# A change to a kernel

A Trainium2 kernel in raw Bass. Each change is traced through the code before it is run; then its result is given, and at the end why.

## The inputs

From the reference program:

~~~python
kernel_name = 'mk_cond_resid_d2_seqx_r2_b19722'
_drawn_inputs = setup_inputs
def setup_inputs(seed: int=0):
    np.random.seed(seed)
    _w = jnp.asarray
    def _rec_inputs():
        import jax
        import jax.numpy as jnp
        _rk = jax.random.key(seed)
        x = -0.000125 + 0.9999 * jax.random.normal(jax.random.fold_in(_rk, 1), (8, 512, 2048), jnp.float32)
        _lenS = 512 - jax.random.randint(jax.random.fold_in(_rk, 7), (8,), 0, max(1, 512 // 4) + 1, jnp.int32)
        _lenS2 = 512 - jax.random.randint(jax.random.fold_in(_rk, 8), (8,), 0, max(1, 512 // 4) + 1, jnp.int32)
        itok_B_3_7 = jax.random.randint(jax.random.fold_in(_rk, 11), (8,), 3, 8, jnp.int32)
        itok_B_0_23 = jax.random.randint(jax.random.fold_in(_rk, 12), (8,), 0, 24, jnp.int32)
        return (x, itok_B_3_7, itok_B_0_23)
    x, itok_B_3_7, itok_B_0_23 = _rec_inputs()
    def _L0_cond_setup():
        import jax, jax.numpy as jnp
        import numpy as np
        MAX_LORAS, OUT, IN = (8, 2048, 2048)
        B, S = (4, 1024)
        key = jax.random.key(seed)
        k1, k2, k3 = jax.random.split(key, 3)
        x = jax.random.normal(k1, (B, S, IN), dtype=jnp.float32)
        weight = jax.random.normal(k2, (MAX_LORAS, OUT, IN), dtype=jnp.float32) * 0.02
        adapter_ids = jax.random.randint(k3, (B,), 0, MAX_LORAS, dtype=jnp.int32)
        return {'x': x, 'weight': weight, 'adapter_ids': adapter_ids}
    _L0_cond_all = _L0_cond_setup()
    _L0_cond_in = {k: v for k, v in _L0_cond_all.items() if k in ('weight',)}
    del _L0_cond_all
    def _L1_cond_setup():
        import jax, jax.numpy as jnp
        import numpy as np
        R = 16
        ALPHA = 32
        SCALING = ALPHA / R
        SLOTS = 32
        IN_F = 2048
        OUT_F = 2048
        B, T = (8, 512)
        key = jax.random.key(seed)
        k1, k2, k3, k4, k5, k6 = jax.random.split(key, 6)
        x = jax.random.normal(k1, (B, T, IN_F), dtype=jnp.float32)
        adapter_mapping = jax.random.randint(k2, (B,), 0, SLOTS, dtype=jnp.int32)
        W = jax.random.normal(k3, (OUT_F, IN_F), dtype=jnp.float32) * 0.02
        b = jax.random.normal(k4, (OUT_F,), dtype=jnp.float32) * 0.02
        lora_As = jax.random.normal(k5, (SLOTS, IN_F, R), dtype=jnp.float32) * 0.02
        lora_Bs = jax.random.normal(k6, (SLOTS, R, OUT_F), dtype=jnp.float32) * 0.02
        return {'x': x, 'adapter_mapping': adapter_mapping, 'W': W, 'b': b, 'lora_As': lora_As, 'lora_Bs': lora_Bs}
    _L1_cond_all = _L1_cond_setup()
    _L1_cond_in = {k: v for k, v in _L1_cond_all.items() if k in ('W', 'b', 'lora_As', 'lora_Bs')}
    del _L1_cond_all
    return {'x': x, 'itok_B_3_7': itok_B_3_7, 'itok_B_0_23': itok_B_0_23, 'L0_cond_weight': _L0_cond_in['weight'], 'L1_cond_W': _L1_cond_in['W'], 'L1_cond_b': _L1_cond_in['b'], 'L1_cond_lora_As': _L1_cond_in['lora_As'], 'L1_cond_lora_Bs': _L1_cond_in['lora_Bs']}
def setup_inputs(seed=0):
    import zlib
    import numpy as np
    out = dict(_drawn_inputs(seed))
    spreads = {}
    factors = {'L1_cond_b': 5.385}
    for name, (base, spread) in spreads.items():
        noise = np.random.default_rng([zlib.crc32(name.encode()), seed]).standard_normal(out[name].shape)
        drawn = base * np.exp(spread * noise) if base else spread * noise
        out[name] = jnp.asarray(drawn.astype(out[name].dtype))
    for name, factor in factors.items():
        out[name] = (out[name] * factor).astype(out[name].dtype)
    return out
~~~

## The kernel

This version passes the check below. Parts that the changes do not touch are left out, as marked.

~~~python
from contextlib import ExitStack
import concourse.bass as bass
from concourse import mybir
P = 128
F32 = mybir.dt.float32
F32R = mybir.dt.float32r
I32 = mybir.dt.int32
ALU = mybir.AluOpType
ACT = mybir.ActivationFunctionType
LORA_SCALING = 32.0 / 16.0
A_SUM = [(2, 0, ALU.subtract), (0, 3, ALU.add), (2, 3, ALU.add), (0, None, None), (0, 1, ALU.add), (3, None, None),
         (1, 3, ALU.subtract)]
S6, S7, S1, S3, S4 = range(5)
B_SUM = [S6, S1, None, S3, None, S4, S7]
B_PLAIN = [None, None, 0, None, 3, None, None]
INTO = [((3, 1),), ((0, 1), (3, 1)), ((2, 1), (3, -1)), ((1, 1), (3, 1)), ((0, -1), (1, 1)), ((0, -1), (2, -1)),
        ((0, 1),)]
FIRST = [1, 3, 2, 0]
LAST = [6, 4, 5, 3]
BEGINS = [(S1, S4, S6), (S3,), (S7,), ()]
ADDS = [(), (S6,), (), (S1, S7)]
SUBTRACTS = [(), (), (S4,), (S3,)]
INNER = 7
IN_X = [True, False, True, False, True, True, False]
BEGIN = [True, True, False, False, False, False, True]
INNER_INTO = [0, 3, 1, 1, 3, 2, 0]
INNER_FIRST = [0, 2, 5, 1]
INNER_LAST = [6, 3, 5, 4]
PLACE = [0, 0, 0, 3, 1, 0, 2]
BANK_BEFORE = [2, 2, 2, 2, 2, 1, 3]
HAS_SUM = [False, True, True, False, True, True, False]
LOW_RANK = {(0, 4): 0, (0, 5): 4, (1, 4): 8, (1, 5): 12, (2, 0): 16, (2, 4): 20, (2, 5): 24, (3, 0): 28,
            (3, 4): 32, (3, 5): 36, (4, 0): 40, (4, 4): 44, (4, 5): 48, (5, 0): 52, (5, 5): 56, (6, 0): 60}
LOW_RANK_OF = [(3, 0), (1, 0), (1, 1), (3, 1), (0, 0), (2, 0), (2, 1), (0, 1)]
def build(nc, xT, ids0, ids1, w0T, w1T, bias, lora_a, lora_b, yT):
    NB, XC, _, KX, TOK = xT.shape
    ADAPTERS, NT, _, KT, _ = w0T.shape
    SLOTS, _, _, R = lora_a.shape
    HALF = KT // 2
    PARTS = 2
    NG = P // (2 * R)
    TILES = NB * NT
    Q = NT // 4
    OUTER = len(A_SUM)
    PER_GROUP = OUTER * INNER
    SEQ = (NB // 4) * PER_GROUP
    UNITS = OUTER * Q
    WL = 5
    BM = 7
    SPLITS = 2
    LOW = 4 * Q * 4
    XS = XC + 1
    def scratch(name, shape):
        return nc.dram_tensor(name, shape, F32, kind="Internal").ap()
    x1s = scratch("x1s", (NB, NT, P, TOK))
    xss = scratch("xss", (NB // 4, 5, 2, HALF, P, TOK))
    w1s = scratch("w1s", (PER_GROUP, Q, P, Q, P))
    hs = scratch("hs", (NB, P, TOK))
    bs = scratch("bs", (NB, 2, P, HALF * P))
    def x1_writes(n):
        quad = n % NT // HALF * 2 + n // NT % 4 // 2
        return 1 + len(BEGINS[quad] + ADDS[quad] + SUBTRACTS[quad])
    def x1_stores(n):
        return sum(x1_writes(i) for i in range(n % 2, n + 1, 2))
    def x_rows(b, c):
        place = (b * XC + c + XC - 1) % XS
        return slice(place * KX, (place + 1) * KX)
    def xc_sums(until):
        return sum(HAS_SUM[s % INNER] for s in range(until))
    def low_rank_tile(s):
        outer, j = divmod(s, INNER)
        first = LOW_RANK.get((outer % OUTER, j))
        return None if first is None else outer // OUTER * LOW + first
    def low_rank_place(i):
        group, e = divmod(i, LOW)
        quad, right = LOW_RANK_OF[e // HALF]
        row, m = divmod(e % HALF, Q)
        return group * 4 + quad % 2 * 2 + right, quad // 2 * HALF + e % HALF, quad, row * 2 + right, m
    with ExitStack() as ctx:
        def sem(name):
            return ctx.enter_context(nc.semaphore(name))
        bias_sb = ctx.enter_context(nc.sbuf_tensor("bias_sb", [P, NT], F32))
        ids_sb = ctx.enter_context(nc.sbuf_tensor("ids_sb", [1, 2, NB], I32))
        banks = [ctx.enter_context(nc.psum_tensor(f"bank{i}", [P, TOK], F32)) for i in range(8)]
        with ExitStack() as first:
            def sb1(name, shape, dt=F32):
                return first.enter_context(nc.sbuf_tensor(name, shape, dt))
# ... lines 88 to 107 left out
        with ExitStack() as second:
            def sb2(name, shape, dt=F32):
                return second.enter_context(nc.sbuf_tensor(name, shape, dt))
# ... lines 111 to 126 left out
        bank_y, bank_x = banks[0:4], banks[4:8]
# ... lines 128 to 139 left out
        tile_done = sem("tile_done")
# ... lines 141 to 144 left out
        x1_stored = [sem(f"x1_stored{s}") for s in range(2)]
# ... lines 146 to 155 left out
        h_stored = sem("h_stored")
        b_stored = sem("b_stored")
# ... lines 158 to 160 left out
        xq_loaded = [sem(f"xq_loaded{i}") for i in range(4)]
        wl_loaded = [sem(f"wl_loaded{i}") for i in range(WL)]
        wl_hi_done = sem("wl_hi_done")
        wl_ready = sem("wl_ready")
        hm_loaded = [sem(f"hm_loaded{i}") for i in range(2)]
        bm_loaded = [sem(f"bm_loaded{i}") for i in range(BM)]
        low_rank_done = sem("low_rank_done")
        low_rank_added = sem("low_rank_added")
        c_loaded = [[sem(f"c_loaded{q}_{i}") for i in range(4)] for q in range(4)]
        y0_last = sem("y0_last")
        y0_last2 = sem("y0_last2")
        y_stored = [[sem(f"y_stored{q}_{i}") for i in range(4)] for q in range(4)]
        term_done = sem("term_done")
        xc_hi_done = sem("xc_hi_done")
        xc_ready = sem("xc_ready")
        acc_done = sem("acc_done")
        acc_free = sem("acc_free")
        def w_parts(n):
            return 2 * PARTS if n == 0 else PARTS
        def w_ks(n, part):
            size = KT // w_parts(n)
            return slice(part * size, (part + 1) * size)
        def w_count(n, part):
            return (n + 1) * PARTS + part + 1 if n > 0 else part + 1
        def w_total(n):
            return (n + 1) * PARTS if n > 0 else 0
        def unit_quads(u):
            return [quad for quad in A_SUM[u // Q][:2] if quad is not None]
        def q_sum_count(u, step):
            return sum(len(unit_quads(i)) - 1 + 4 for i in range(u)) + (step > 0) * (len(unit_quads(u)) - 1) + (
                0, 0, 2, 3, 4)[step]
        def q_load_count(u, buf):
            return sum((v + i) % 3 == buf for v in range(u + 1) for i in range(len(unit_quads(v))))
        def piece(u, which):
            return q_raw[u % 3][:, which // 2, which % 2 * Q:(which % 2 + 1) * Q]
        def place_of(group, quad, i):
            return group * 4 + quad % 2 * 2 + i % 2, quad // 2 * HALF + i // 2 * Q
        C_LOADS = {4: (3, 3), 7: (3, 1), 11: (3, 2), 14: (0, 0), 16: (0, 3), 19: (0, 1), 22: (0, 2),
                   25: (1, 0), 28: (1, 2), 31: (1, 1), 34: (1, 3), 37: (2, 0), 40: (2, 2), 43: (2, 1), 46: (2, 3)}
        q_store = [[(0, 0), (6, 1), (5, 3)], [(1, 3), (4, 2)], [(2, 0)], [(3, 1)]]
        Q_STORES = [3, 5, 6, 7]
        block = ctx.enter_context(nc.Block())
        @block.sync
        def _(sp):
            def load_x_first(c):
                sp.dma_start(x_raw[:, x_rows(0, c)], xT[0, c]).then_inc(x_first[c], 16)
# ... lines 207 to 210 left out
            for b in range(NB):
                adapter = sp.value_load(ids_sb[0:1, 0, b:b + 1], min_val=0, max_val=ADAPTERS - 1)
                for t in range(NT):
# ... lines 214 to 217 left out
                    for part in range(w_parts(n)):
                        ks = w_ks(n, part)
                        sp.dma_start(w_raw[s][:, ks], w0T[bass.ds(adapter, 1), t, :, ks]
                                     .rearrange("a p k o -> (a p) k o")
                                     ).then_inc(w_first[part] if n == 0 else w_loaded[s][part], 16)
                        if n == 0:
                            for c in ((), (2, 3), (4,), (5, 6, 7))[part]:
# ... lines 225 to 227 left out
                        sp.dma_start(bias_sb[:], bias).then_inc(bias_loaded, 16)
            def load_bm(i):
                b, o = low_rank_place(i)[0:2]
                sp.dma_start(bm[i % BM][:].bitcast(F32), bs[b, o // HALF, :, o % HALF * P:(o % HALF + 1) * P]
                             ).then_inc(bm_loaded[i % BM], 16)
            def load_hm(i):
                place = i // NT % 2
                sp.dma_start(hm[place][:].bitcast(F32), hs[low_rank_place(i)[0]]).then_inc(hm_loaded[place], 16)
            sp.wait_ge(q_stored, UNITS * INNER * 16)
            sp.wait_ge(x1_sum, TILES - NT + KX)
            for s in range(SEQ):
                for m in range(Q):
                    n = s * Q + m
                    if n >= WL:
                        sp.wait_ge(acc_done, n - WL + 1)
                    sp.dma_start(wl[n % WL][:, 1].bitcast(F32), w1s[s % PER_GROUP, m]).then_inc(wl_loaded[n % WL], 16)
                    if n == 2 * WL:
                        sp.wait_ge(b_stored, NB * 2 * 16)
                        for i in range(BM):
                            load_bm(i)
                        load_hm(0)
                        load_hm(NT)
                    old = low_rank_tile((n - WL) // Q) if n >= WL else None
                    if old is not None:
                        i = old + (n - WL) % Q
                        sp.wait_ge(low_rank_done, i + 1)
                        if i + BM < 2 * LOW:
                            load_bm(i + BM)
                        if (i + 1) % NT == 0 and i + 1 + NT < 2 * LOW:
                            sp.wait_ge(h_stored, NB * 16)
                            load_hm(i + 1 + NT)
            b, t = place_of(SEQ // PER_GROUP - 1, 0, INNER_INTO[INNER - 1])
            for m in range(1, Q, 2):
                sp.wait_ge(acc_free, (SEQ - 1) * Q + m + 1)
                sp.dma_start(yT[b, t + m], c0[:, INNER_INTO[INNER - 1], m]).then_inc(y0_last, 16)
            sp.wait_ge(y0_last, Q // 2 * 16)
        @block.gpsimd
        def _(pool):
            def load_x(b, c):
                pool.dma_start(x_raw[:, x_rows(b, c)], xT[b, c]).then_inc(x_loaded[c], 16)
            def load_a(b):
                slot = pool.value_load(ids_sb[0:1, 1, b:b + 1], min_val=0, max_val=SLOTS - 1)
                pool.dma_start(a_raw[:], lora_a[bass.ds(slot, 1)]
                               .rearrange("s p k r -> (s p) k r")).then_inc(a_loaded, 16)
            def load_b(b, half):
                if 2 * b + half > 0:
                    pool.wait_ge(b_ready, 2 * b + half)
                slot = pool.value_load(ids_sb[0:1, 1, b:b + 1], min_val=0, max_val=SLOTS - 1)
                for copy in range(P // R):
                    pool.dma_start(b_raw[copy * R:(copy + 1) * R, :],
                                   lora_b[bass.ds(slot, 1), :, half * HALF * P:(half + 1) * HALF * P]
                                   .rearrange("s r n -> (s r) n")).then_inc(b_loaded, 16)
            def store_b(b, half):
                pool.wait_ge(b_ready, 2 * b + half + 1)
                pool.dma_start(bs[b, half], b_mix[:].bitcast(F32)).then_inc(b_stored, 16)
            def store_h(b):
                pool.wait_ge(h_ready, (b + 1) * (NG // 2))
                pool.dma_start(hs[b], h_mix[:].bitcast(F32)).then_inc(h_stored, 16)
            def load_q(u):
                for i, quad in enumerate(unit_quads(u)):
                    buf = (u + i) % 3
                    for row in range(2):
                        tile = quad // 2 * HALF + row * Q + u % Q
                        ks = slice(quad % 2 * HALF, quad % 2 * HALF + HALF)
                        pool.dma_start(q_raw[buf][:, row], w1T[tile, :, ks]).then_inc(q_loaded[buf], 16)
            def store_q(u, step):
                if step == 0:
                    pool.wait_ge(q_loaded[u % 3], q_load_count(u, u % 3) * 2 * 16)
                pool.wait_ge(q_added, q_sum_count(u, step + 1))
                for j, which in q_store[step]:
                    pool.dma_start(w1s[u // Q * INNER + j, u % Q], piece(u, which)).then_inc(q_stored, 16)
            def load_xq(outer, q):
                group, o = divmod(outer, OUTER)
                row, right = q // 2 * Q, q % 2
                if B_SUM[o] is None:
                    source = x1s[group * 4 + B_PLAIN[o] % 2 * 2 + right,
                                 B_PLAIN[o] // 2 * HALF + row:B_PLAIN[o] // 2 * HALF + row + Q]
                else:
                    source = xss[group, B_SUM[o], right, row:row + Q]
                pool.dma_start(xq[q][:], source.rearrange("t p n -> p t n")).then_inc(xq_loaded[q], 16)
            def load_c(group, quad, i):
                b, t = place_of(group, quad, i)
                pool.dma_start(c_sum[quad][:, i], x1s[b, t:t + Q].rearrange("t p n -> p t n")
                               ).then_inc(c_loaded[quad][i], 16)
            def wl_lo(n):
                pool.wait_ge(wl_hi_done, n + 1)
                w = wl[n % WL]
                pool.tensor_tensor(w[:, 1], w[:, 1].bitcast(F32), w[:, 0].bitcast(F32), ALU.subtract
                                   ).then_inc(wl_ready, 1)
            pool.wait_ge(ids1_loaded, 16)
# ... lines 318 to 322 left out
            for b in range(NB):
                for t in range(NT):
                    n = b * NT + t
                    s = n % 2
                    quad = t // HALF * 2 + b % 4 // 2
                    pool.wait_ge(x1_sum, n + 1)
                    pool.dma_start(x1s[b, t], x1_raw[s][:]).then_inc(x1_stored[s], 16)
                    for i in BEGINS[quad]:
                        pool.dma_start(xss[b // 4, i, b % 2, t % HALF], x1_raw[s][:]).then_inc(x1_stored[s], 16)
                    for i in ADDS[quad]:
                        pool.dma_start(xss[b // 4, i, b % 2, t % HALF], x1_raw[s][:],
                                       accum_op=ALU.add).then_inc(x1_stored[s], 16)
                    for i in SUBTRACTS[quad]:
                        negatives += 1
                        pool.wait_ge(x1_neg_done, negatives)
                        pool.dma_start(xss[b // 4, i, b % 2, t % HALF], x1_neg[s][:],
                                       accum_op=ALU.add).then_inc(x1_stored[s], 16)
                    if t % KX == KX - 1:
                        next_b, next_c = divmod(b * XC + t // KX + XS, XC)
# ... lines 342 to 352 left out
                    if n < UNITS * 4:
                        u, step = divmod(n, 4)
                        store_q(u, step)
                        if step == 1 and u + 1 < UNITS:
                            pool.wait_ge(q_stored, u * INNER * 16)
                            load_q(u + 1)
                    if n == TILES - 11:
                        pool.wait_ge(q_stored, UNITS * INNER * 16)
                        load_xq(0, 0)
                    if n == TILES - 3:
                        pool.wait_ge(w_ready, w_total(TILES))
                        load_xq(0, 1)
                        load_xq(0, 3)
                    if n == TILES - 2:
                        pool.wait_ge(tile_done, TILES - 1)
                        load_xq(0, 2)
                        for i in range(3):
                            wl_lo(i)
            pool.wait_ge(tile_done, TILES)
            load_c(0, 3, 0)
            for n in range(3, SEQ * Q + 13):
                if n < SEQ * Q:
                    wl_lo(n)
                s, step = divmod(n - 4, Q)
                outer, j = divmod(s, INNER)
                if step == 3 and s >= 0:
                    if outer < SEQ // INNER - 1 and j in (3, 4, 5):
                        pool.wait_ge(xc_ready, (s + 2) * SPLITS)
                        for q in ((1, 3), (0,), (2,))[j - 3]:
                            load_xq(outer + 1, q)
                if n == 10:
                    store_h(NB - 1)
                if n == 17:
                    pool.wait_ge(h_stored, NB * 16)
                    pool.wait_ge(b_stored, NB * 2 * 16)
                    for i in range(2):
                        pool.wait_ge(x1_stored[i], x1_stores(TILES - 2 + i) * 16)
                if n in C_LOADS:
                    load_c(0, *C_LOADS[n])
                if step == 1 and s >= 1:
                    for done, load in ((s - 1, False), (s - 3, True)):
                        if not 0 <= done < SEQ:
                            continue
                        done_outer, done_j = divmod(done, INNER)
                        group, o = divmod(done_outer, OUTER)
                        i = INNER_INTO[done_j]
                        for quad, _ in INTO[o]:
                            if LAST[quad] == o and INNER_LAST[i] == done_j:
                                b, t = place_of(group, quad, i)
                                if load and group == 0:
                                    pool.wait_ge(y_stored[quad][i], 16)
                                    load_c(1, quad, i)
                                if not load and done < SEQ - 1:
                                    pool.wait_ge(acc_free, (done + 1) * Q)
                                    pool.dma_start(yT[b, t:t + Q].rearrange("t p n -> p t n"), c_sum[quad][:, i]
                                                   ).then_inc(y_stored[quad][i], 16)
            for quad in range(4):
                for i in range(4):
                    last = LAST[quad] == OUTER - 1 and INNER_LAST[i] == INNER - 1
                    pool.wait_ge(y_stored[quad][i], (1 if last else 2) * 16)
        @block.scalar
        def _(act):
            def w_hi_part(n, part):
                s = n % 2
                if n == 0:
                    act.wait_ge(w_first[part], 16)
                else:
                    act.wait_ge(w_loaded[s][part], (n + 1) // 2 * 16)
                ks = w_ks(n, part)
                act.activation(w_hi[s][:, ks], w_raw[s][:, ks], ACT.Copy).then_inc(w_hi_done, 1)
            def x_hi_part(b, c):
                if b == 0:
                    act.wait_ge(x_first[c], 16)
                else:
                    act.wait_ge(x_loaded[c], b * 16)
                act.activation(x_hi[:, c * KX:(c + 1) * KX, :], x_raw[:, x_rows(b, c), :],
                               ACT.Copy).then_inc(x_hi_done, 1)
            def a_hi(b):
                act.wait_ge(a_loaded, (b + 1) * 16)
                for g in range(NG):
                    act.activation(a_mix[:, :, g, 0:R], a_raw[:], ACT.Copy).then_inc(a_hi_done, 1)
            def h_hi(b):
                act.wait_ge(h_done, b + 1)
                if b > 0:
                    act.wait_ge(h_stored, b * 16)
                act.activation(h_mix[:], h_sum[:], ACT.Copy).then_inc(h_hi_done, 1)
            def b_hi(b, half):
                act.wait_ge(b_loaded, (2 * b + half + 1) * 16 * (P // R))
                if b + half > 0:
                    act.wait_ge(b_stored, (2 * b + half) * 16)
                act.activation(b_mix[:], b_raw[:], ACT.Copy, scale=LORA_SCALING).then_inc(b_hi_done, 1)
            def x1_hi_part(n):
                s = n % 2
# ... lines 446 to 456 left out
            def wl_hi(n):
                act.wait_ge(wl_loaded[n % WL], (n // WL + 1) * 16)
                if n >= WL:
                    act.wait_ge(acc_done, n - WL + 1)
                act.activation(wl[n % WL][:, 0], wl[n % WL][:, 1].bitcast(F32), ACT.Copy).then_inc(wl_hi_done, 1)
            def xc_hi(s, h):
                ks = slice(h * (Q // SPLITS), (h + 1) * (Q // SPLITS))
                place = PLACE[s % INNER]
                if s >= 2:
                    act.wait_ge(acc_done, (s - 1) * Q)
                if HAS_SUM[s % INNER]:
                    act.wait_ge(term_done, xc_sums(s) * SPLITS + h + 1)
                else:
                    act.wait_ge(xq_loaded[place], (s // INNER + 1) * 16)
                act.activation(xc[s % 2][:, 0, ks], xq[place][:, ks], ACT.Copy).then_inc(xc_hi_done, 1)
            for c in range(XC):
                x_hi_part(0, c)
# ... lines 474 to 478 left out
            for b in range(NB):
                for t in range(NT):
                    n = b * NT + t
                    if t == NT - 1 and b < NB - 1:
                        for c in range(XC - 1):
                            act.wait_ge(x_free, b * (XC - 1) + c + 1)
                            x_hi_part(b + 1, c)
                    act.wait_ge(tile_done, n + 1)
                    if n + 2 < TILES:
                        for part in range(PARTS):
# ... lines 489 to 497 left out
                    if n == TILES - 4:
                        act.wait_ge(x1_sum, TILES - HALF + KX)
                        for h in range(SPLITS):
                            xc_hi(0, h)
                    if n == TILES - 2:
                        for i in range(3):
                            wl_hi(i)
            act.wait_ge(x1_sum, TILES)
            xc_hi(1, 0)
            for n in range(3, SEQ * Q):
                s, m = divmod(n, Q)
                wl_hi(n)
                if m >= 2 and s + 1 < SEQ:
                    xc_hi(s + 1, m - 2)
                if n == 4:
                    h_hi(NB - 1)
            b, t = place_of(SEQ // PER_GROUP - 1, 0, INNER_INTO[INNER - 1])
            for m in range(0, Q, 2):
                act.wait_ge(acc_free, (SEQ - 1) * Q + m + 1)
                act.dma_start(yT[b, t + m], c0[:, INNER_INTO[INNER - 1], m]).then_inc(y0_last2, 16)
            act.wait_ge(y0_last2, Q // 2 * 16)
        @block.vector
        def _(dve):
            def w_lo_part(n, part):
                s = n % 2
                ks = w_ks(n, part)
                dve.wait_ge(w_hi_done, w_count(n, part))
                dve.tensor_tensor(w_lo[s][:, ks], w_raw[s][:, ks], w_hi[s][:, ks].bitcast(F32),
                                  ALU.subtract).then_inc(w_ready, 1)
            def x_lo_part(b, c):
                ks = slice(c * KX, (c + 1) * KX)
                dve.wait_ge(x_hi_done, b * XC + c + 1)
                dve.tensor_tensor(x_lo[:, ks, :], x_raw[:, x_rows(b, c), :], x_hi[:, ks, :].bitcast(F32),
                                  ALU.subtract).then_inc(x_ready, 1)
            def a_lo(b):
                for g in range(NG):
                    dve.wait_ge(a_hi_done, b * NG + g + 1)
                    dve.tensor_tensor(a_mix[:, :, g, R:2 * R], a_raw[:], a_mix[:, :, g, 0:R].bitcast(F32),
                                      ALU.subtract).then_inc(a_ready, 1)
            def h_lo(b):
                dve.wait_ge(h_hi_done, b + 1)
                for g in range(1, NG, 2):
                    rows = slice(g * 2 * R, (g + 1) * 2 * R)
                    dve.tensor_tensor(h_mix[rows, :], h_sum[rows, :], h_mix[rows, :].bitcast(F32),
                                      ALU.subtract).then_inc(h_ready, 1)
            def b_lo(b, half):
                dve.wait_ge(b_hi_done, 2 * b + half + 1)
                dve.scalar_tensor_tensor(out=b_mix[P // 2:P, :], in0=b_raw[P // 2:P, :], scalar=LORA_SCALING,
                                         in1=b_mix[P // 2:P, :].bitcast(F32), op0=ALU.mult,
                                         op1=ALU.subtract).then_inc(b_ready, 1)
            def add_low_rank(i, bank):
                b, o, quad, inner, m = low_rank_place(i)
                dve.wait_ge(low_rank_done, i + 1)
                dve.wait_ge(c_loaded[quad][inner], (i // LOW + 1) * 16)
                tile = c_sum[quad][:, inner, m]
                dve.scalar_tensor_tensor(out=tile, in0=bank[:], scalar=bias_sb[:, o:o + 1], in1=tile, op0=ALU.add,
                                         op1=ALU.add).then_inc(low_rank_added, 1)
            def sum_q(u, step):
                a = [piece(u, which) for which in range(4)]
                if step == 0:
# ... lines 558 to 563 left out
                if step == 1:
                    dve.wait_ge(q_added, q_sum_count(u, 1))
                    dve.wait_ge(q_stored, (u * INNER + Q_STORES[0]) * 16)
                    dve.tensor_tensor(a[3], a[3], a[2], ALU.add).then_inc(q_added, 1)
                    dve.wait_ge(q_added, q_sum_count(u, 1) + 1)
                    dve.tensor_tensor(a[2], a[0], a[2], ALU.subtract).then_inc(q_added, 1)
# ... lines 570 to 575 left out
            def add_terms(s, h):
# ... lines 577 to 581 left out
                if j == 1:
                    dve.wait_ge(xq_loaded[1], loads)
                    dve.wait_ge(xc_ready, (s - 1) * SPLITS + h + 1)
                    dve.tensor_tensor(into, xq[1][:, ks], into, ALU.subtract).then_inc(term_done, 1)
                if j in (2, 4):
                    dve.wait_ge(xq_loaded[3], loads)
# ... lines 588 to 592 left out
            def xc_lo(s, h):
                if s >= SEQ:
                    return
                ks = slice(h * (Q // SPLITS), (h + 1) * (Q // SPLITS))
                dve.wait_ge(xc_hi_done, s * SPLITS + h + 1)
                dve.tensor_tensor(xc[s % 2][:, 1, ks], xq[PLACE[s % INNER]][:, ks], xc[s % 2][:, 0, ks].bitcast(F32),
                                  ALU.subtract).then_inc(xc_ready, 1)
# ... lines 600 to 606 left out
            for b in range(NB):
                for t in range(NT):
# ... lines 609 to 616 left out
                    row = x_rows(b, t // KX).start + t % KX
                    dve.tensor_tensor(x1_raw[s][:], sums[s][:], x_raw[:, row, :], ALU.add).then_inc(x1_sum, 1)
                    if n + 2 < TILES:
                        for part in range(PARTS):
# ... lines 621 to 642 left out
            for s in range(SEQ):
# ... lines 644 to 646 left out
                bank = bank_x if IN_X[j] else bank_y
                first_low = low_rank_tile(s)
                for m in range(Q):
                    dve.wait_ge(acc_done, s * Q + m + 1)
                    if s > 0:
                        dve.wait_ge(acc_free, (s - 1) * Q + m + 1)
                    for quad, sign in INTO[o]:
                        tile = c_sum[quad][:, i, m]
                        if m == 0 and FIRST[quad] == o and INNER_FIRST[i] == j:
                            dve.wait_ge(c_loaded[quad][i], (group + 1) * 16)
                        if sign > 0:
                            op = dve.tensor_tensor(tile, bank[m][:], tile, ALU.add)
                        else:
                            op = dve.tensor_tensor(tile, tile, bank[m][:], ALU.subtract)
                    op.then_inc(acc_free, 1)
                    if first_low is not None:
                        dve.wait_ge(acc_free, s * Q + m + 1)
                        add_low_rank(first_low + m, bank_y[m])
                    if s > 0 and m in (0, 1):
                        xc_lo(s + 1, m)
                    if m == Q - 1:
                        for h in range(SPLITS):
                            add_terms(s + 2, h)
        @block.tensor
        def _(pe):
            def add_h(n):
                b, t, s = n // NT, n % NT, n % 2
                pe.wait_ge(x1_ready, n + 1)
                if t == 0:
                    pe.wait_ge(a_ready, (b + 1) * NG)
                    if b > 0:
                        pe.wait_ge(h_ready, b * (NG // 2))
                a_k = a_mix[:, t, :, :].rearrange("p q r -> p (q r)")
                pe.matmul(h_sum[:], a_k, x1_hi[s][:], start=(t == 0), stop=False)
                mm = pe.matmul(h_sum[:], a_k, x1_lo[s][:], start=False, stop=(t == NT - 1))
                mm.then_inc(h_done if t == NT - 1 else h_part, 1)
            for b in range(NB):
                for t in range(NT):
                    n = b * NT + t
                    s = n % 2
                    if n >= 2:
                        pe.wait_ge(x1_sum, n - 1)
                    for k in range(KT):
                        size = KT // w_parts(n)
                        if k % size == 0:
                            pe.wait_ge(w_ready, w_count(n, k // size))
                        if t == 0 and k % KX == 0:
                            pe.wait_ge(x_ready, b * XC + k // KX + 1)
                        pe.matmul(sums[s][:], w_hi[s][:, k, :], x_hi[:, k, :], start=(k == 0), stop=False)
                        pe.matmul(sums[s][:], w_hi[s][:, k, :], x_lo[:, k, :], start=False, stop=False)
                        mm = pe.matmul(sums[s][:], w_lo[s][:, k, :], x_hi[:, k, :], start=False,
                                       stop=(k == KT - 1))
                        if k == KT - 1:
                            mm.then_inc(tile_done, 1)
                        elif t == NT - 1 and k % KX == KX - 1:
                            mm.then_inc(x_free, 1)
                    if n > 0:
                        add_h(n - 1)
            for s in range(SEQ):
                outer, j = divmod(s, INNER)
                bank = bank_x if IN_X[j] else bank_y
                first_low, before = low_rank_tile(s), low_rank_tile(s - 1)
                for m in range(Q):
                    n = s * Q + m
                    w, x = wl[n % WL], xc[s % 2]
                    if s >= BANK_BEFORE[j]:
                        pe.wait_ge(acc_free, (s - BANK_BEFORE[j]) * Q + m + 1)
                    if s == 1 and m == 2:
                        pe.wait_ge(h_ready, NB * (NG // 2))
                    if j in (1, 6) and before is not None:
                        pe.wait_ge(low_rank_added, before + m + 1)
                    pe.wait_ge(wl_ready, n + 1)
                    for k in range(Q):
                        if m == 0 and k % (Q // SPLITS) == 0:
                            pe.wait_ge(xc_ready, s * SPLITS + k // (Q // SPLITS) + 1)
                        pe.matmul(bank[m][:], w[:, 0, k, :], x[:, 0, k, :], start=(k == 0 and BEGIN[j]), stop=False,
                                  skip_group_check=not BEGIN[j])
# ... lines 724 to 730 left out
                    if first_low is not None:
                        i = first_low + m
                        if j == 5 and before is not None:
                            pe.wait_ge(low_rank_added, before + m + 1)
                        elif s > 0:
                            pe.wait_ge(acc_free, (s - 1) * Q + m + 1)
                        pe.wait_ge(hm_loaded[i // NT % 2], (i // NT // 2 + 1) * 16)
                        pe.wait_ge(bm_loaded[i % BM], (i // BM + 1) * 16)
                        pe.matmul(bank_y[m][:], bm[i % BM][:], hm[i // NT % 2][:], start=True, stop=True
                                  ).then_inc(low_rank_done, 1)
def kernel(x, itok_B_3_7, itok_B_0_23, L0_cond_weight, L1_cond_W, L1_cond_b, L1_cond_lora_As, L1_cond_lora_Bs):
    import numpy as np
    import concourse.bacc as bacc
    from concourse.bass_utils import run_bass_kernel_spmd
    nb, tok, d = x.shape
    nt, kt, kx = d // P, d // P, 2
    c = np.ascontiguousarray
    arrays = {
        "xT": c(x.reshape(nb, tok, kt // kx, kx, P).transpose(0, 2, 4, 3, 1)),
        "ids0": c(itok_B_3_7.reshape(1, nb)),
        "ids1": c(itok_B_0_23.reshape(1, nb)),
        "w0T": c(L0_cond_weight.reshape(-1, nt, P, kt, P).transpose(0, 1, 4, 3, 2)),
        "w1T": c(L1_cond_W.reshape(nt, P, kt, P).transpose(0, 3, 2, 1)),
        "bias": c(L1_cond_b.reshape(nt, P).T),
        "lora_a": c(L1_cond_lora_As.reshape(-1, kt, P, L1_cond_lora_As.shape[2]).transpose(0, 2, 1, 3)),
        "lora_b": c(L1_cond_lora_Bs),
    }
    nc = bacc.Bacc("TRN2", target_bir_lowering=False, num_devices=1, dynamic_dma_scratch_size=4096)
    args = [nc.dram_tensor(name, a.shape, mybir.dt.from_np(a.dtype), kind="ExternalInput").ap()
            for name, a in arrays.items()]
    yT = nc.dram_tensor("yT", (nb, nt, P, tok), F32, kind="ExternalOutput").ap()
    build(nc, *args, yT)
    r = run_bass_kernel_spmd(nc, [arrays], core_ids=[0])
    return c(r.results[0]["yT"].reshape(nb, d, tok).transpose(0, 2, 1))
~~~

## The check

Each version is built for the chip and then run in the instruction-level simulator with its race detector on. The run must end, and the outputs must be finite and agree with the reference within bounds. A version can fail by a data race, a semaphore race, a deadlock, NaN or inf, wrong values, a read of memory that it has not written, or a refusal by the build. The simulator fills memory that was never written with NaN and refuses most reads of bytes that still belong to an earlier tile.

## Change 1, to the kernel above

~~~diff
--- before.py
+++ after.py
@@ -31,7 +31,8 @@
 HAS_SUM = [False, True, True, False, True, True, False]
 LOW_RANK = {(0, 4): 0, (0, 5): 4, (1, 4): 8, (1, 5): 12, (2, 0): 16, (2, 4): 20, (2, 5): 24, (3, 0): 28,
             (3, 4): 32, (3, 5): 36, (4, 0): 40, (4, 4): 44, (4, 5): 48, (5, 0): 52, (5, 5): 56, (6, 0): 60}
-LOW_RANK_OF = [(3, 0), (1, 0), (1, 1), (3, 1), (0, 0), (2, 0), (2, 1), (0, 1)]
+LOW_RANK_OF = [(3, 0, 0), (3, 0, 1), (3, 1, 0), (3, 1, 1), (0, 0, 0), (2, 0, 0), (2, 1, 0), (2, 0, 1),
+               (1, 0, 0), (1, 1, 0), (1, 0, 1), (1, 1, 1), (2, 1, 1), (0, 0, 1), (0, 1, 0), (0, 1, 1)]
 def build(nc, xT, ids0, ids1, w0T, w1T, bias, lora_a, lora_b, yT):
     NB, XC, _, KX, TOK = xT.shape
     ADAPTERS, NT, _, KT, _ = w0T.shape
@@ -52,7 +53,6 @@
     XS = XC + 1
     def scratch(name, shape):
         return nc.dram_tensor(name, shape, F32, kind="Internal").ap()
-    x1s = scratch("x1s", (NB, NT, P, TOK))
     xss = scratch("xss", (NB // 4, 5, 2, HALF, P, TOK))
     w1s = scratch("w1s", (PER_GROUP, Q, P, Q, P))
     hs = scratch("hs", (NB, P, TOK))
@@ -71,11 +71,20 @@
         outer, j = divmod(s, INNER)
         first = LOW_RANK.get((outer % OUTER, j))
         return None if first is None else outer // OUTER * LOW + first
+    def low_rank_until(s):
+        return sum(Q for i in range(s + 1) if low_rank_tile(i) is not None)
+    def begun_by(s):
+        outer, j = divmod(s, INNER)
+        if INNER_FIRST[INNER_INTO[j]] != j or outer % OUTER not in FIRST:
+            return None, None
+        return FIRST.index(outer % OUTER), "DVE" if outer % OUTER == 0 else "ACT"
+    def begun_count(s, m):
+        return sum(Q for i in range(s) if begun_by(i)[1] == "ACT") + (m if begun_by(s)[1] == "ACT" else 0)
     def low_rank_place(i):
         group, e = divmod(i, LOW)
-        quad, right = LOW_RANK_OF[e // HALF]
-        row, m = divmod(e % HALF, Q)
-        return group * 4 + quad % 2 * 2 + right, quad // 2 * HALF + e % HALF, quad, row * 2 + right, m
+        quad, right, row = LOW_RANK_OF[e // Q]
+        m = e % Q
+        return group * 4 + quad % 2 * 2 + right, quad // 2 * HALF + row * Q + m, quad, row * 2 + right, m
     with ExitStack() as ctx:
         def sem(name):
             return ctx.enter_context(nc.semaphore(name))
@@ -166,7 +175,9 @@
         bm_loaded = [sem(f"bm_loaded{i}") for i in range(BM)]
         low_rank_done = sem("low_rank_done")
         low_rank_added = sem("low_rank_added")
-        c_loaded = [[sem(f"c_loaded{q}_{i}") for i in range(4)] for q in range(4)]
+        c_begun = sem("c_begun")
+        x1_loaded = sem("x1_loaded")
+        x1_added = sem("x1_added")
         y0_last = sem("y0_last")
         y0_last2 = sem("y0_last2")
         y_stored = [[sem(f"y_stored{q}_{i}") for i in range(4)] for q in range(4)]
@@ -195,8 +206,6 @@
             return q_raw[u % 3][:, which // 2, which % 2 * Q:(which % 2 + 1) * Q]
         def place_of(group, quad, i):
             return group * 4 + quad % 2 * 2 + i % 2, quad // 2 * HALF + i // 2 * Q
-        C_LOADS = {4: (3, 3), 7: (3, 1), 11: (3, 2), 14: (0, 0), 16: (0, 3), 19: (0, 1), 22: (0, 2),
-                   25: (1, 0), 28: (1, 2), 31: (1, 1), 34: (1, 3), 37: (2, 0), 40: (2, 2), 43: (2, 1), 46: (2, 3)}
         q_store = [[(0, 0), (6, 1), (5, 3)], [(1, 3), (4, 2)], [(2, 0)], [(3, 1)]]
         Q_STORES = [3, 5, 6, 7]
         block = ctx.enter_context(nc.Block())
@@ -231,7 +240,7 @@
                 sp.dma_start(bm[i % BM][:].bitcast(F32), bs[b, o // HALF, :, o % HALF * P:(o % HALF + 1) * P]
                              ).then_inc(bm_loaded[i % BM], 16)
             def load_hm(i):
-                place = i // NT % 2
+                place = i // Q % 2
                 sp.dma_start(hm[place][:].bitcast(F32), hs[low_rank_place(i)[0]]).then_inc(hm_loaded[place], 16)
             sp.wait_ge(q_stored, UNITS * INNER * 16)
             sp.wait_ge(x1_sum, TILES - NT + KX)
@@ -246,16 +255,16 @@
                         for i in range(BM):
                             load_bm(i)
                         load_hm(0)
-                        load_hm(NT)
+                        load_hm(Q)
                     old = low_rank_tile((n - WL) // Q) if n >= WL else None
                     if old is not None:
                         i = old + (n - WL) % Q
                         sp.wait_ge(low_rank_done, i + 1)
                         if i + BM < 2 * LOW:
                             load_bm(i + BM)
-                        if (i + 1) % NT == 0 and i + 1 + NT < 2 * LOW:
+                        if (i + 1) % Q == 0 and i + 1 + Q < 2 * LOW:
                             sp.wait_ge(h_stored, NB * 16)
-                            load_hm(i + 1 + NT)
+                            load_hm(i + 1 + Q)
             b, t = place_of(SEQ // PER_GROUP - 1, 0, INNER_INTO[INNER - 1])
             for m in range(1, Q, 2):
                 sp.wait_ge(acc_free, (SEQ - 1) * Q + m + 1)
@@ -300,15 +309,15 @@
                 group, o = divmod(outer, OUTER)
                 row, right = q // 2 * Q, q % 2
                 if B_SUM[o] is None:
-                    source = x1s[group * 4 + B_PLAIN[o] % 2 * 2 + right,
+                    source = yT[group * 4 + B_PLAIN[o] % 2 * 2 + right,
                                  B_PLAIN[o] // 2 * HALF + row:B_PLAIN[o] // 2 * HALF + row + Q]
                 else:
                     source = xss[group, B_SUM[o], right, row:row + Q]
                 pool.dma_start(xq[q][:], source.rearrange("t p n -> p t n")).then_inc(xq_loaded[q], 16)
-            def load_c(group, quad, i):
+            def store_c(group, quad, i):
                 b, t = place_of(group, quad, i)
-                pool.dma_start(c_sum[quad][:, i], x1s[b, t:t + Q].rearrange("t p n -> p t n")
-                               ).then_inc(c_loaded[quad][i], 16)
+                pool.dma_start(yT[b, t:t + Q].rearrange("t p n -> p t n"), c_sum[quad][:, i],
+                               accum_op=ALU.add).then_inc(y_stored[quad][i], 16)
             def wl_lo(n):
                 pool.wait_ge(wl_hi_done, n + 1)
                 w = wl[n % WL]
@@ -326,7 +335,7 @@
                     s = n % 2
                     quad = t // HALF * 2 + b % 4 // 2
                     pool.wait_ge(x1_sum, n + 1)
-                    pool.dma_start(x1s[b, t], x1_raw[s][:]).then_inc(x1_stored[s], 16)
+                    pool.dma_start(yT[b, t], x1_raw[s][:]).then_inc(x1_stored[s], 16)
                     for i in BEGINS[quad]:
                         pool.dma_start(xss[b // 4, i, b % 2, t % HALF], x1_raw[s][:]).then_inc(x1_stored[s], 16)
                     for i in ADDS[quad]:
@@ -368,8 +377,6 @@
                         load_xq(0, 2)
                         for i in range(3):
                             wl_lo(i)
-            pool.wait_ge(tile_done, TILES)
-            load_c(0, 3, 0)
             for n in range(3, SEQ * Q + 13):
                 if n < SEQ * Q:
                     wl_lo(n)
@@ -387,25 +394,21 @@
                     pool.wait_ge(b_stored, NB * 2 * 16)
                     for i in range(2):
                         pool.wait_ge(x1_stored[i], x1_stores(TILES - 2 + i) * 16)
-                if n in C_LOADS:
-                    load_c(0, *C_LOADS[n])
-                if step == 1 and s >= 1:
-                    for done, load in ((s - 1, False), (s - 3, True)):
-                        if not 0 <= done < SEQ:
-                            continue
-                        done_outer, done_j = divmod(done, INNER)
-                        group, o = divmod(done_outer, OUTER)
-                        i = INNER_INTO[done_j]
-                        for quad, _ in INTO[o]:
-                            if LAST[quad] == o and INNER_LAST[i] == done_j:
-                                b, t = place_of(group, quad, i)
-                                if load and group == 0:
-                                    pool.wait_ge(y_stored[quad][i], 16)
-                                    load_c(1, quad, i)
-                                if not load and done < SEQ - 1:
-                                    pool.wait_ge(acc_free, (done + 1) * Q)
-                                    pool.dma_start(yT[b, t:t + Q].rearrange("t p n -> p t n"), c_sum[quad][:, i]
-                                                   ).then_inc(y_stored[quad][i], 16)
+                if step == 2 and s == SEQ - 4:
+                    pool.wait_ge(xc_ready, (SEQ - INNER + 4) * SPLITS)
+                    b, t = place_of(SEQ // PER_GROUP - 1, 0, INNER_INTO[INNER - 1])
+                    pool.dma_start(xq[3][:], yT[b, t:t + Q].rearrange("t p n -> p t n")).then_inc(x1_loaded, 16)
+                if step == 1 and s >= 1 and s - 1 < SEQ - 1:
+                    done_outer, done_j = divmod(s - 1, INNER)
+                    group, o = divmod(done_outer, OUTER)
+                    i = INNER_INTO[done_j]
+                    for quad, _ in INTO[o]:
+                        if LAST[quad] == o and INNER_LAST[i] == done_j:
+                            pool.wait_ge(acc_free, s * Q)
+                            pool.wait_ge(low_rank_added, low_rank_until(s - 1))
+                            if quad == 3:
+                                pool.wait_ge(xq_loaded[i], (group * OUTER + B_PLAIN.index(3) + 1) * 16)
+                            store_c(group, quad, i)
             for quad in range(4):
                 for i in range(4):
                     last = LAST[quad] == OUTER - 1 and INNER_LAST[i] == INNER - 1
@@ -502,11 +505,28 @@
                     if n == TILES - 2:
                         for i in range(3):
                             wl_hi(i)
+            def begin_c(s, m):
+                quad, engine = begun_by(s)
+                if engine != "ACT":
+                    return
+                i, j = INNER_INTO[s % INNER], s % INNER
+                act.wait_ge(acc_free, s * Q + m + 1)
+                if s == INNER and m == 0:
+                    act.wait_ge(h_stored, NB * 16)
+                    act.wait_ge(b_stored, NB * 2 * 16)
+                    for slot in range(2):
+                        act.wait_ge(x1_stored[slot], x1_stores(TILES - 2 + slot) * 16)
+                if s >= PER_GROUP and m == 0:
+                    act.wait_ge(y_stored[quad][i], 16)
+                bank = bank_x if IN_X[j] else bank_y
+                act.activation(c_sum[quad][:, i, m], bank[m][:], ACT.Copy).then_inc(c_begun, 1)
             act.wait_ge(x1_sum, TILES)
             xc_hi(1, 0)
             for n in range(3, SEQ * Q):
                 s, m = divmod(n, Q)
                 wl_hi(n)
+                if n >= Q:
+                    begin_c(s - 1, m)
                 if m >= 2 and s + 1 < SEQ:
                     xc_hi(s + 1, m - 2)
                 if n == 4:
@@ -545,10 +565,11 @@
                 dve.scalar_tensor_tensor(out=b_mix[P // 2:P, :], in0=b_raw[P // 2:P, :], scalar=LORA_SCALING,
                                          in1=b_mix[P // 2:P, :].bitcast(F32), op0=ALU.mult,
                                          op1=ALU.subtract).then_inc(b_ready, 1)
-            def add_low_rank(i, bank):
+            def add_low_rank(s, i, bank):
                 b, o, quad, inner, m = low_rank_place(i)
                 dve.wait_ge(low_rank_done, i + 1)
-                dve.wait_ge(c_loaded[quad][inner], (i // LOW + 1) * 16)
+                if begun_count(s, 0) > 0:
+                    dve.wait_ge(c_begun, begun_count(s, 0))
                 tile = c_sum[quad][:, inner, m]
                 dve.scalar_tensor_tensor(out=tile, in0=bank[:], scalar=bias_sb[:, o:o + 1], in1=tile, op0=ALU.add,
                                          op1=ALU.add).then_inc(low_rank_added, 1)
@@ -650,18 +671,30 @@
                     dve.wait_ge(acc_done, s * Q + m + 1)
                     if s > 0:
                         dve.wait_ge(acc_free, (s - 1) * Q + m + 1)
+                        if begun_count(s - 1, m + 1) > 0:
+                            dve.wait_ge(c_begun, begun_count(s - 1, m + 1))
                     for quad, sign in INTO[o]:
                         tile = c_sum[quad][:, i, m]
-                        if m == 0 and FIRST[quad] == o and INNER_FIRST[i] == j:
-                            dve.wait_ge(c_loaded[quad][i], (group + 1) * 16)
-                        if sign > 0:
+                        if begun_by(s) == (quad, "ACT"):
+                            continue
+                        if begun_by(s) == (quad, "DVE"):
+                            if group > 0 and m == 0:
+                                dve.wait_ge(y_stored[quad][i], 16)
+                            op = dve.tensor_copy(tile, bank[m][:])
+                        elif sign > 0:
                             op = dve.tensor_tensor(tile, bank[m][:], tile, ALU.add)
                         else:
                             op = dve.tensor_tensor(tile, tile, bank[m][:], ALU.subtract)
                     op.then_inc(acc_free, 1)
+                    if s == SEQ - 2:
+                        dve.wait_ge(x1_loaded, 16)
+                        last = c_sum[0][:, INNER_INTO[INNER - 1], m]
+                        dve.tensor_tensor(last, xq[3][:, m], last, ALU.add).then_inc(x1_added, 1)
+                    if s == SEQ - 1:
+                        dve.wait_ge(x1_added, m + 1)
                     if first_low is not None:
                         dve.wait_ge(acc_free, s * Q + m + 1)
-                        add_low_rank(first_low + m, bank_y[m])
+                        add_low_rank(s, first_low + m, bank_y[m])
                     if s > 0 and m in (0, 1):
                         xc_lo(s + 1, m)
                     if m == Q - 1:
@@ -711,6 +744,8 @@
                     w, x = wl[n % WL], xc[s % 2]
                     if s >= BANK_BEFORE[j]:
                         pe.wait_ge(acc_free, (s - BANK_BEFORE[j]) * Q + m + 1)
+                        if begun_by(s - BANK_BEFORE[j])[1] == "ACT":
+                            pe.wait_ge(c_begun, begun_count(s - BANK_BEFORE[j], m + 1))
                     if s == 1 and m == 2:
                         pe.wait_ge(h_ready, NB * (NG // 2))
                     if j in (1, 6) and before is not None:
@@ -734,9 +769,9 @@
                             pe.wait_ge(low_rank_added, before + m + 1)
                         elif s > 0:
                             pe.wait_ge(acc_free, (s - 1) * Q + m + 1)
-                        pe.wait_ge(hm_loaded[i // NT % 2], (i // NT // 2 + 1) * 16)
+                        pe.wait_ge(hm_loaded[i // Q % 2], (i // Q // 2 + 1) * 16)
                         pe.wait_ge(bm_loaded[i % BM], (i // BM + 1) * 16)
-                        pe.matmul(bank_y[m][:], bm[i % BM][:], hm[i // NT % 2][:], start=True, stop=True
+                        pe.matmul(bank_y[m][:], bm[i % BM][:], hm[i // Q % 2][:], start=True, stop=True
                                   ).then_inc(low_rank_done, 1)
 def kernel(x, itok_B_3_7, itok_B_0_23, L0_cond_weight, L1_cond_W, L1_cond_b, L1_cond_lora_As, L1_cond_lora_Bs):
     import numpy as np
~~~

### Trace

1. Hunks in order.
- `LOW_RANK_OF`: 16 entries of (quad, right, row), four tiles each.
- Scratch `x1s` removed.
- New helpers `low_rank_until`, `begun_by`, `begun_count`; `low_rank_place` reindexed.
- Semaphores: `c_loaded` out; `c_begun`, `x1_loaded`, `x1_added` in. `C_LOADS` out.
- SP: `load_hm` alternates every Q tiles, not every NT.
- Pool: x1 goes to `yT`; plain `load_xq` reads `yT`; `load_c` becomes the accumulating `store_c`; late load of x1 into `xq[3]`; stores gain waits.
- ACT: `begin_c` copies PSUM into `c_sum`.
- DVE: `tensor_copy` begins, `c_begun` waits, an add of `xq[3]` at s = SEQ-2, a wait on `x1_added` at s = SEQ-1.
- PE: `c_begun` wait before bank reuse; `hm` index.
Sizes: NB=8, NT=16, Q=4, INNER=7, PER_GROUP=49, SEQ=98, LOW=64.

2. Are all 16 blocks covered, each after its begin? `LOW_RANK_OF` names each (quad, right, row) once. `i`=0 at (0,4) is quad 3 inner 0, begun (0,0). 4 at (0,5) is inner 2, begun in that very step, with `dve.wait_ge(acc_free, s * Q + m + 1)` before the add. 16 at (2,0) is quad 0 inner 0, begun (1,0). 20 at (2,4) is quad 2 inner 0, begun (2,0). 28 at (3,0) is quad 2 inner 2, begun (2,5), the step before; `begun_count(s, 0)` covers it. 44 at (4,4) is quad 1 inner 3, stored after (4,4); `low_rank_until(s - 1)` includes it. 60 at (6,0) is quad 0 inner 3. Closed.

3. Can `op` be undefined or wrongly signed? FIRST=[1,3,2,0]. At o=1 quad 0 is skipped and quad 3 gives `op`; at o=2 quad 2 is skipped (its sign is +1); at o=3 quad 1 is skipped. At o=0 DVE copies. Closed.

4. Can ACT and DVE, or PE, collide on a bank? `begin_c` waits `acc_free, s * Q + m + 1`, so DVE has finished that bank. DVE at s+1, m waits `c_begun` through m before its next read, which is on bank m of either set; PE waits `begun_count(s - BANK_BEFORE[j], m + 1)`. DVE may start s, m+1 while ACT reads bank m, a different bank. A low-rank matmul into `bank_y[m]` occurs at j 0, 4, 5; for example at s=(1,5), ACT begin of j=5 quad 0 reads bank_x (IN_X[5] is True), while low rank uses bank_y. For j=0 with IN_X True, likewise. Closed.

5. Does `hm` keep up? Loads happen at i=0 and 4, then after i=3 for 8, and so on; PE waits `(i // Q // 2 + 1) * 16` on place `i // Q % 2`. At i=8: place 0, value 32, the second load. At i=127: place 1, value 256, the sixteenth. Closed.

6. Is `yT` read as x1 before accumulation? Plain o=4 reads quad 3. During outer 3 the loads are issued at j=3 step 3 (q 1, 3), j=4 (q 0), j=5 (q 2). Stores: i=1 at j=4 step 1, i=3 at j=5, i=2 at j=6, i=0 at the next j=0, all issued later than their load. The wait is `(group * OUTER + 5) * 16` on `xq_loaded[i]`, the fifth load for group 0. No deadlock. Quad 0's plain read at o=2 is long finished by o=6. The x1 writes are waited for at n=17; the first `store_c` comes after s=24. Accumulate on the Pool queue is SWDGE, as the Trainium skill's DMA page requires. Closed.

7. Who protects the overlaid bytes of `c_sum`? The layout is left out. `c_sum[3][:, 0]` was loaded after `tile_done, TILES`; DVE now writes after `acc_done` 1, later in PE order. i=3 was loaded at n=4, now after `acc_done` 5, whose `wl_ready` passed Pool's n=4. i=1 and i=2 are later than before too. Quads 0, 1, 2 begin at s ≥ 7, behind ACT's waits on `h_stored`, `b_stored` and both `x1_stored`. Nothing printed shows a loss. Group 1 begins wait `y_stored` 16, which only group 0's store gives.

8. Is the late load into `xq[3]` safe? It is issued at s=94 step 2, n=382, after `xc_ready` 95*2, covering sums through s=94. The j=4 term (s=95) may still read `xq[3]`, since `add_terms(95)` follows `xc_lo(94)`. But `wl_lo(382)` waits `wl_hi_done` 383, and ACT ran `xc_hi(95, ...)` at n=378 and 379, behind `term_done`. That orders the term before the load. Closed (the term line itself is left out).

9. Is the x1 add ordered with the last accumulation? At s=96, after `op.then_inc(acc_free, 1)`, DVE does `dve.tensor_tensor(last, xq[3][:, m], last, ALU.add).then_inc(x1_added, 1)` on `c_sum[0][:, 0, m]`. At s=97 (j=6, `INNER_INTO[6]`=0, o=6) the accumulation reads and rewrites that same tile. The line `if s == SEQ - 1: dve.wait_ge(x1_added, m + 1)` stands after that accumulation, not before it. Which waits do precede it?
- m=0: `acc_done` 389. PE needed `xc_ready` 195 and 196, from `xc_lo(97, 0)` and `xc_lo(97, 1)`, issued after the x1 adds for m=0 and m=1. Those two have a path.
- m=2: `acc_free` 387 is the s=96, m=2 accumulation, issued before x1 add 2. `x1_added` has been waited for only up to 2, and x1 add 2 gives 3. `acc_free` 388 comes after x1 add 2, but is not yet waited for.
- m=3: `acc_free` 388 precedes x1 add 3; `x1_added` reached only 3, and 4 is needed.

10. Does another chain cover m=2 or 3? PE at s=97 waits `acc_free` (94*4+m+1), far back; `before` is None, as (6,5) is not in `LOW_RANK`. `wl_ready` for n=390 and 391 goes back to ACT, whose waits are `acc_done` 386 and 387, PE's own. Pool's store at s=96 step 1 waits `acc_free` 384. ACT's `begin_c(96)` returns at once. No path contains x1 add 2 or 3. The DVE queue is FIFO, but the Trainium skill's VectorE page says the drain does not make a same-engine read-after-write safe, though it measured that one intervening DVE op removes the stale read. Intervening ops exist here, so the value is likely right; the semaphore order is nevertheless missing. Elsewhere the code places such a wait before the reuse: `dve.wait_ge(acc_free, (s - 1) * Q + m + 1)`, and PE's `low_rank_added` wait at j=1, covering the tile of (6,0).

11. Do the final stores read a finished tile? SP and ACT wait `acc_free` 97*4+m+1, after the accumulation, and the `xq[3]` read of `yT` is completed through `x1_loaded`. Only the pair in step 9 stays open.

12. Weighing. Banks, `hm`, DRAM order and low-rank order close. The remaining fault is the read-modify-write of `c_sum[0][:, 0, 2]` and `[:, 0, 3]` at s=97 against the x1 add at s=96: two DVE accesses with no completion wait between them, on every schedule. The race detector is expected to report it; values would probably be right. The doubt is whether intervening ops on one engine satisfy the detector.

Verdict before the run: it fails with a data race (chance of passing: 17 in 100).

### Result

The version failed with a data race.

~~~text
RaceCondition: Single-core race (core 0)
READ(c0) without proper synchronization with prior op WRITE(c0) which is DVE instruction #1784, but this READ is only synchronized with DVE instructions through #1783.
Prior Instruction I-13402 : DVE TensorTensor wait:S[x1_loaded]>=16 out=[dt.float32@c0_set+1024:[[8192, 128], [1, 512]]] in=[dt.float32@xq3_set+1024:[[2048, 128], [1, 512]], dt.float32@c0_set+1024:[[8192, 128], [1, 512]]] op=AluOpType.add  update:S[x1_added]++1
Current Instruction I-13422 : DVE TensorTensor wait:S[c_begun]>=96 out=[dt.float32@c0_set+1024:[[8192, 128], [1, 512]]] in=[dt.float32@bank2_set:[[512, 128], [1, 512]], dt.float32@c0_set+1024:[[8192, 128], [1, 512]]] op=AluOpType.add  update:S[acc_free]++1
~~~

## Trying a fix

Step 9 found this: I-13402 is the x1 add into c0_set+1024, which is m=2 at s=96; I-13422 is the s=97 accumulation reading it. Synchronization reaches #1783, one short of #1784. The x1_added wait must precede the accumulation.

~~~diff
--- before.py
+++ after.py
@@ -674,4 +674,6 @@
                         if begun_count(s - 1, m + 1) > 0:
                             dve.wait_ge(c_begun, begun_count(s - 1, m + 1))
+                    if s == SEQ - 1:
+                        dve.wait_ge(x1_added, m + 1)
                     for quad, sign in INTO[o]:
                         tile = c_sum[quad][:, i, m]
@@ -691,6 +693,4 @@
                         last = c_sum[0][:, INNER_INTO[INNER - 1], m]
                         dve.tensor_tensor(last, xq[3][:, m], last, ALU.add).then_inc(x1_added, 1)
-                    if s == SEQ - 1:
-                        dve.wait_ge(x1_added, m + 1)
                     if first_low is not None:
                         dve.wait_ge(acc_free, s * Q + m + 1)
~~~

At s=97 each accumulation now waits for m+1 completed x1 adds, so it follows the add on its own tile. All four adds are issued at s=96, so the wait cannot deadlock, and the final stores still follow acc_free. The new risk is only a fault that this race hid, perhaps in the overlaid memory or the late use of xq[3], whose lines are partly left out. A pass is likely. Chance of passing: 86 in 100.

The patched version passed the check.

The pass confirms that this race is gone and that no second fault shows in the simulator; the version was not run on a chip. The patch cures the fault: each s=97 accumulation now waits for the completed x1 add on its own tile, m=3 included. No part of the change is lost. At m=0 and m=1 the wait orders nothing new, as step 9's path already held. No other printed place needs the same move.

## Why change 1 failed

The deciding rule is the detector's: queue order alone does not order a DVE read after a DVE write; a completion wait or an explicit drain is needed. Before the change x1 came in with `load_c`, awaited on `c_loaded` at the tile's first accumulation, so no separate add fell between s=91 and s=97.

On a chip harm is unlikely: the Trainium skill's VectorE page measured that one intervening DVE op removes the stale read, though not on this kernel.

The trace in hindsight. The forecast was right. Step 9 decided it, naming m=2, `acc_free` 387 and the value 3 that is not yet waited for; step 10 ruled out other chains.

Step 2 is false where it says of tile 28 at (3,0) "begun (2,5), the step before": (2,5) is s=19 and (3,0) is s=21, two steps before. `begun_count(s, 0)` covers it still.

The result settles step 12's doubt: intervening DVE ops do not satisfy the detector. Step 7 rested on the layout left out, and step 8 on the term lines partly left out; the pass of the patched version raised no fault there. "Values would probably be right" was a guess, and no run tests it. No second fault showed.

To carry over. When a change inserts a separate read-modify-write on an accumulator tile, check for each index that a wait which covers its completion stands before the next access to that tile. That may be a wait on its own semaphore or, as at m=0 and m=1 here, a chain of waits from a later instruction of the same engine. A wait on the increment of the instruction just before the inserted one does not cover it.
